# Macaron layer: routed feed-forward, causal attention and second routed feed-forward

A Trainium2 kernel in raw Bass, and a series of changes to it. Each change is traced through the code, then its result is given.

The kernel takes 16 chunks of 512 tokens through a routed eight-expert feed-forward block, a 16-head attention block and a second routed feed-forward block, each after a layer normalisation. `steps(c)` returns one list of steps per phase, and every engine walks that list and runs its own part of each step, so work of neighbouring chunks overlaps; phases 2 to 13 run in a hardware loop, two phases per trip. TensorE writes `up_ps`, `down_ps`, `score_ps`, `o_ps` and `shared_ps` in PSUM; VectorE and ScalarE read them, GpSimd computes the normalisation scales and splits `k`, and SP issues the DMAs. Counting semaphores order the engines: almost every wait inside a phase names a total computed from the chunk, call, tile or head, and `SHARED_AT` numbers the users of the one `shared_ps` bank.

## The inputs

The reference program's inputs, by name, type and shape:

~~~text
L0_attn_x: float32 [32, 256, 128]
L0_attn_Wq: float32 [128, 128]
L0_attn_bq: float32 [128]
L0_attn_Wk: float32 [128, 128]
L0_attn_bk: float32 [128]
L0_attn_Wv: float32 [128, 128]
L0_attn_bv: float32 [128]
L0_attn_Wo: float32 [128, 128]
L0_attn_bo: float32 [128]
L0_ffn_Wr: float32 [128, 8]
L0_ffn_br: float32 [8]
L0_ffn_W1: float32 [8, 128, 256]
L0_ffn_b1: float32 [8, 256]
L0_ffn_W2: float32 [8, 256, 128]
L0_ffn_b2: float32 [8, 128]
~~~

## The kernel

This version passes the check below. Parts that the changes do not touch are left out, as marked.

~~~python
import concourse.bass as bass
from concourse import mybir
from contextlib import ExitStack
F32 = mybir.dt.float32
F32R = mybir.dt.float32r
BF16 = mybir.dt.bfloat16
ALU = mybir.AluOpType
ACT = mybir.ActivationFunctionType
AX = mybir.AxisListType
P = 128
D = 128
T = 256
B = 32
CH = 512
TT = CH // P
NC = B * T // CH
H, HD = 16, 8
E, HID = 8, 256
EPS = 1e-5
QSCALE = 1.0 / float(HD) ** 0.5
PIECES = 6
ROWS_QK = PIECES * HD
ROWS_A = ROWS_QK + 2
ROWS_B = ROWS_A + 3
HSLOT = 16
LOOP_FROM, LOOP_TO = 2, 14
def call_ff1(k):
    return k if k < 2 else 2 * k - 2
def call_ff2(k):
    return 2 * k + 3 if k < NC - 2 else 16 + k
def steps(c):
    def there(k):
        return 0 <= k < NC
    att_b = {19: [0], 20: [1], 21: [2], 22: [3, 4], 23: [5], 24: [6], 25: [7, 8], 26: [9], 27: [10],
# ... lines 35 to 38 left out
    for k in range(32):
# ... lines 40 to 59 left out
        if there(c - 1):
            if k == 1:
                out.append(("pv", c - 1, 3))
                out.append(("seed_x2", c - 1))
            if 3 <= k <= 6:
                out.append(("normalise", c - 1, k - 3))
            if k == 7:
                out.append(("transpose_o", c - 1))
            if k == 8:
                out.append(("project_o", c - 1))
                out.append(("ln", 2, c - 1))
            if k == 10:
                out.append(("transpose_x", 2, c - 1))
            if k == 11:
                out.append(("route", 2, c - 1))
            if k == 13:
                out.append(("transpose_g", 2, c - 1))
            if k == 14:
                out.append(("bias_down", 2, c - 1))
        if there(c) and k == 16:
            out.append(("send_max", c))
        if there(c + 1):
            if k == 18:
                out.append(("ln", 0, c + 1))
            if k == 20:
                out.append(("transpose_x", 0, c + 1))
            if k == 21:
                out.append(("project_q", c + 1))
            if k == 22:
                out.append(("project_k", c + 1))
            if k == 23:
                out.append(("project_v", c + 1))
        if there(c + 2):
            if k == 24:
                out.append(("ln", 1, c + 2))
            if k == 26:
                out.append(("transpose_x", 1, c + 2))
            if k == 27:
                out.append(("route", 1, c + 2))
            if k == 29:
                out.append(("transpose_g", 1, c + 2))
            if k == 30:
                out.append(("bias_down", 1, c + 2))
    return out
SHARED = ("normalise", "transpose_o", "project_o", "transpose_x", "route", "transpose_g", "bias_down",
          "send_max", "project_q", "project_k", "project_v")
SHARED_AT = {s: n for n, s in enumerate(s for c in range(-2, NC + 2) for s in steps(c) if s[0] in SHARED)}
def macaron_kernel(nc, x, wq, bq, wk, bk, wv, bv, wo, bo, wr, br, w1, b1, w2, b2,
# ... lines 108 to 110 left out
    with ExitStack() as ctx:
        def sb(name, shape, dt=F32):
            return ctx.enter_context(nc.sbuf_tensor(name, shape, dt))
        def sem(name):
            return ctx.enter_context(nc.semaphore(name))
# ... lines 116 to 184 left out
        up_ps = ctx.enter_context(nc.psum_tensor("up_ps", [P, 2, CH], F32))
        down_ps = ctx.enter_context(nc.psum_tensor("down_ps", [P, 2, TT, D], F32))
        score_ps = ctx.enter_context(nc.psum_tensor("score_ps", [P, 2, CH], F32))
        o_ps = ctx.enter_context(nc.psum_tensor("o_ps", [P, CH], F32))
        shared_ps = ctx.enter_context(nc.psum_tensor("shared_ps", [P, CH], F32))
# ... lines 190 to 211 left out
        ksplit = sem("ksplit")
        qk_out = sem("qk_out")
        qk_in = sem("qk_in")
        max_filled = sem("max_filled")
        max_taken = sem("max_taken")
        max_step = sem("max_step")
        max_in = sem("max_in")
        exp_filled = sem("exp_filled")
        exp_done = sem("exp_done")
        pv_filled = sem("pv_filled")
        o_copied = sem("o_copied")
        rec_done = sem("rec_done")
        held = sem("held")
        x2_seeded = sem("x2_seeded")
        LOADS = 26
        GATE_STEPS, SPLIT_STEPS, MAX_STEPS = 10, 4, 5
        block = ctx.enter_context(nc.Block())
        class Phase:
            def __init__(self, c, i=None):
                self.c, self.i = c, i
            def count(self, f):
                if self.i is None:
                    return f(0)
                return f(0) + self.i * (f(2) - f(0))
        def phases(eng, body):
            for c in range(-2, LOOP_FROM):
                body(Phase(c))
            with eng.Fori(0, (LOOP_TO - LOOP_FROM) // 2) as i:
                for c in range(LOOP_FROM, LOOP_FROM + 2):
                    body(Phase(c, i))
            for c in range(LOOP_TO, NC + 2):
                body(Phase(c))
        def shared_count(ph, s):
            def f(o):
                at = s[:-1] + (s[-1] + o,) if s[0] in ("transpose_x", "route", "transpose_g", "bias_down", "transpose_o",
                                                       "project_o", "send_max", "project_q", "project_k",
                                                       "project_v") else (s[0], s[1] + o, s[2])
                return SHARED_AT[at] + 1
            return ph.count(f)
        def call(which, k):
            return call_ff1(k) if which == 1 else call_ff2(k)
        def hold(eng):
            eng.sem_inc(held, 1)
        def ln_count(ph, which, k, per):
            return ph.count(lambda o: per * (k + o if which == 0 else call(which, k + o)))
        @block.sync
        def _(sp):
            for dst, src in ((w1_f[:, :], w1), (w2_sb[:, :, :, :], w2), (b1_sb[:, :], b1), (b2_sb[:, :], b2),
                             (wr_sb[:, :], wr), (br_bc[:, :], br.partition_broadcast(P)),
                             (wqk_f[:, 0, :], wq), (wqk_f[:, 1, :], wk), (wv_sb[:, :], wv), (wo_sb[:, :], wo),
                             (bq_sb[:, :], bq), (bk_sb[:, :], bk), (bv_bc[:, :], bv.partition_broadcast(P)),
                             (bo_bc[:, :], bo.partition_broadcast(P)), (id_f[:, :], ident), (id_b[:, :], ident_b),
                             (mask_sb[:, :], mask_b), (tri_sb[:, :, :].rearrange("p e f -> p (e f)"),
                                                       tri.partition_broadcast(P))):
                sp.dma_start(dst, src).then_inc(loaded, 16)
            for st, rows in ((q_st, qrows), (k_st, krows)):
                sp.dma_start(st[0][ROWS_QK:64, :, :], rows).then_inc(loaded, 16)
            for st, rows in ((q_st, qrows), (k_st, krows)):
                for i, a in ((0, 1), (1, 0), (1, 1)):
                    sp.dma_start(st[i][64 * a + ROWS_QK:64 * a + 64, :, :], rows).then_inc(loaded, 16)
            for k in range(2):
                sp.dma_start(x_in[:, k, :, :], x_v[k]).then_inc(x_loaded[k], 16)
            def body(ph):
                for s in steps(ph.c):
                    if s[0] == "load_x":
                        k = s[1]
                        sp.wait_ge(shared_emptied, shared_count(ph, ("bias_down", 1, k - 2)))
                        hold(sp)
                        sp.dma_start(x_in[:, k % 2, :, :], x_v[ph.count(lambda o: k + o)])\
                            .then_inc(x_loaded[k % 2], 16)
                    if s[0] == "store":
                        k = s[1]
                        sp.wait_ge(down_added, ph.count(lambda o: 16 * call_ff2(k + o) + 16))
                        hold(sp)
                        sp.dma_start(out_v[ph.count(lambda o: k + o)], y_out[:, k % 2, :, :])\
                            .then_inc(out_stored[k % 2], 16)
                    if s[0] == "send_max":
                        c = s[1]
                        sp.wait_ge(shared_emptied, shared_count(ph, s))
                        hold(sp)
                        for a in range(2):
                            for piece in range(3):
                                row = 64 * a + ROWS_A + piece
                                src = piece * H + a * (H // 2)
                                sp.dma_start(q_st[c % 2][row:row + 1, :, :], mx_t[src:src + H // 2, :])\
                                    .then_inc(max_in, 16)
                    if s[0] == "project_v":
                        c = s[1]
                        sp.wait_ge(qsplit, ph.count(lambda o: SPLIT_STEPS * (c + o + 1)))
                        hold(sp)
                        for z, part, dup in ((zq, q_part, False), (zk, k_part, True)):
                            if dup:
                                sp.wait_ge(ksplit, ph.count(lambda o: SPLIT_STEPS * (c + o + 1)))
                                hold(sp)
                                src = (part[:, 0:1, :].broadcast_to([P, 3, CH]),
                                       part[:, 1:2, :].broadcast_to([P, 2, CH]), part[:, 2:3, :])
                            else:
                                src = (part[:, 0:3, :], part[:, 0:2, :], part[:, 0:1, :])
                            for (r0, r1), sr in zip(((0, 3), (3, 5), (5, 6)), src):
                                sp.dma_start(z[c % 2, :, r0:r1, :], sr).then_inc(qk_out, 16)
                        sp.wait_ge(qk_out, ph.count(lambda o: 96 * (c + o + 1)))
                        hold(sp)
                        if c >= 2:
                            sp.wait_ge(exp_filled, ph.count(lambda o: H * (c + o - 1)))
                            hold(sp)
                        for z, st in ((zq, q_st), (zk, k_st)):
                            zr = z[c % 2].rearrange("(t a d) r n -> a (d r) t n", a=2, d=HD)
                            for a in range(2):
                                sp.dma_start(st[c % 2][64 * a:64 * a + ROWS_QK, :, :], zr[a]).then_inc(qk_in, 16)
            phases(sp, body)
            for k in range(2):
                sp.wait_ge(out_stored[k], 16 * NC // 2)
        @block.gpsimd
        def _(pool):
            for st in v_st:
                nc.gpsimd.memset(st[:, :, :, :], 0.0)
            nc.gpsimd.memset(minus_half[:, :], -0.5).then_inc(cleared, 1)
            pool.wait_ge(cleared, 1)
            for st in v_st:
                last = nc.gpsimd.memset(st[:, :, :, HD:HD + 1], 1.0)
            last.then_inc(cleared, 1)
            pool.wait_ge(loaded, 16 * LOADS)
            def body(ph):
                for s in steps(ph.c):
                    if s[0] == "ln":
                        which, k = s[1], s[2]
                        m = min(which, 1)
                        pool.wait_ge(moments_done[m], ln_count(ph, which, k, TT) + TT)
                        hold(pool)
                        nc.gpsimd.tensor_scalar(var_eps[:, m, :], mv[:, m, :, 1], EPS, None, ALU.add)\
                            .then_inc(var_done[m], 1)
                        pool.wait_ge(var_done[m], ln_count(ph, which, k, 1) + 1)
                        nc.gpsimd.tensor_tensor(rstd[:, m, :], var_eps[:, m, :], minus_half[:, :], ALU.pow)\
                            .then_inc(rstd_done[m], 1)
                    if s[0] == "seed_x2":
                        c = s[1]
                        pool.wait_ge(down_added, ph.count(lambda o: 16 * call_ff1(c + o) + 16))
                        if c >= 2:
                            pool.wait_ge(shared_emptied, shared_count(ph, ("bias_down", 2, c - 2)))
                        nc.gpsimd.tensor_tensor(x2[:, c % 2, :, :], x1[:, c % 2, :, :],
                                                bo_bc[:, :].unsqueeze(1).broadcast_to([P, TT, D]), ALU.add)\
                            .then_inc(x2_seeded, 1)
                    if s[0] == "project_k":
                        c = s[1]
                        def step(n):
                            return ph.count(lambda o: SPLIT_STEPS * (c + o) + n)
                        pool.wait_ge(shared_emptied, shared_count(ph, s))
                        if c >= 1:
                            pool.wait_ge(qk_out, ph.count(lambda o: 96 * (c + o)))
                        hold(pool)
                        nc.gpsimd.tensor_copy(k_part[:, 0, :], k_f[:, :]).then_inc(ksplit, 1)
                        pool.wait_ge(ksplit, step(1))
                        nc.gpsimd.tensor_tensor(k_rest[:, :], k_f[:, :], k_part[:, 0, :], ALU.subtract)\
                            .then_inc(ksplit, 1)
                        pool.wait_ge(ksplit, step(2))
                        hold(pool)
                        nc.gpsimd.tensor_copy(k_part[:, 1, :], k_rest[:, :]).then_inc(ksplit, 1)
                        pool.wait_ge(ksplit, step(3))
                        nc.gpsimd.tensor_tensor(k_part[:, 2, :], k_rest[:, :], k_part[:, 1, :], ALU.subtract)\
                            .then_inc(ksplit, 1)
            phases(pool, body)
        @block.scalar
        def _(act):
            act.wait_ge(loaded, 16 * LOADS)
            act.wait_ge(weights_split, 5)
            def body(ph):
                for s in steps(ph.c):
                    if s[0] == "up":
                        which, k, t = s[1:]
                        tile = ph.count(lambda o: HSLOT * call(which, k + o) + t)
                        act.wait_ge(up_filled, tile + 1)
                        if HSLOT * call(which, k) + t >= 4:
                            act.wait_ge(down_filled, tile - t % 2 - 2)
                        nc.scalar.activation(hid[:, t % 4, :], up_ps[:, t % 2, :], ACT.Relu,
                                             bias=b1_sb[:, t:t + 1]).then_inc(up_relued, 1)
                    if s[0] == "score_exp":
# ... lines 388 to 391 left out
                        nc.scalar.activation(prob[:, h % 8, :, :, :].rearrange("p b s n -> p b (s n)"),
                                             score_ps[:, :, 0:3 * P], ACT.Exp).then_inc(exp_done, 1)
                    if s[0] == "pv":
                        c, g = s[1], s[2]
# ... lines 396 to 399 left out
                    if s[0] == "transpose_x":
# ... lines 401 to 406 left out
                        elif call(which, k) >= 1:
                            act.wait_ge(xsplit[1], ph.count(lambda o: 2 * call(which, k + o)))
                        nc.scalar.activation(xt[:, m, :], shared_ps[:, :], ACT.Copy).then_inc(shared_emptied, 1)
                    if s[0] == "route":
                        which, k = s[1], s[2]
                        act.wait_ge(gate_step, ph.count(lambda o: GATE_STEPS * call(which, k + o) + 2))
                        nc.scalar.activation(expd[:, :, :], below[:, :, :], ACT.Exp).then_inc(gate_exp, 1)
                    if s[0] == "transpose_g":
# ... lines 415 to 442 left out
        def _(dve):
            dve.wait_ge(loaded, 16 * LOADS)
            w1_hi_f, w1_hi_r = w1_hi[:, :].bitcast(F32), w1_hi[:, :]
            nc.vector.tensor_copy(w1_hi_r, w1_f[:, :]).then_inc(weights_split, 1)
# ... lines 447 to 452 left out
            def body(ph):
                for s in steps(ph.c):
                    if s[0] == "down":
                        which, k, t = s[1:]
                        e, half = t // 2, t % 2
                        n = call(which, k)
                        acc = x1 if which == 1 else y_out
                        at = ph.count(lambda o: HSLOT * call(which, k + o) + t)
                        dve.wait_ge(down_filled, at + 1)
                        if e >= 1:
                            dve.wait_ge(down_added, at - 1)
                        elif half == 0:
                            dve.wait_ge(shared_emptied, shared_count(ph, ("bias_down", which, k)))
                        for tt in (2 * half, 2 * half + 1):
                            last = nc.vector.scalar_tensor_tensor(
                                out=acc[:, k % 2, tt, :], in0=down_ps[:, half, tt % 2, :],
                                scalar=gates[:, n % 2, tt, e:e + 1], in1=acc[:, k % 2, tt, :],
                                op0=ALU.mult, op1=ALU.add)
                        last.then_inc(down_added, 1)
                    if s[0] == "ln":
                        which, k = s[1], s[2]
                        m = min(which, 1)
                        src = (x1, x_in, x2)[which]
                        if which == 0:
                            dve.wait_ge(down_added, ph.count(lambda o: 16 * call_ff1(k + o) + 16))
                        elif which == 1:
                            dve.wait_ge(x_loaded[k % 2], ph.count(lambda o: 16 * ((k + o) // 2 + 1)))
                        else:
                            dve.wait_ge(shared_emptied, shared_count(ph, ("project_o", k)))
                        for tt in range(TT):
                            nc.vector.bn_stats(stats[:, m, tt, :], src[:, k % 2, tt, :]).then_inc(stats_done[m], 1)
                        dve.wait_ge(stats_done[m], ln_count(ph, which, k, TT) + TT)
                        first = k == 0 and which < 2
                        if not first:
                            dve.wait_ge(rstd_done[m], ln_count(ph, which, k, 1))
                        hold(dve)
                        for tt in range(TT):
                            nc.vector.bn_aggr(mv[:, m, tt, :], stats[:, m, tt, :]).then_inc(moments_done[m], 1)
                        dve.wait_ge(rstd_done[m], ln_count(ph, which, k, 1) + 1)
                        dve.wait_ge(moments_done[m], ln_count(ph, which, k, TT) + TT)
                        if which == 0 and k >= 1:
                            dve.wait_ge(shared_filled, shared_count(ph, ("transpose_x", 0, k - 1)))
                        elif which > 0 and not first:
                            dve.wait_ge(xsplit[1], ph.count(lambda o: 2 * call(which, k + o)))
                        for tt in range(TT):
                            nc.vector.tensor_scalar(xn[:, m, tt, :], src[:, k % 2, tt, :], mv[:, m, tt, 0:1],
                                                    rstd[:, m, tt:tt + 1], ALU.subtract, ALU.mult)\
                                .then_inc(xn_done[m], 1)
                    if s[0] == "transpose_x":
# ... lines 502 to 508 left out
                        else:
                            n = call(which, k)
                            hi, lo = xf_hi[:, n % 2, :], xf_lo[:, n % 2, :]
                            if n >= 2:
                                dve.wait_ge(up_filled, ph.count(lambda o: HSLOT * (call(which, k + o) - 1)))
                        nc.vector.tensor_copy(hi, xt[:, m, :]).then_inc(xsplit[m], 1)
                        dve.wait_ge(xsplit[m], ln_count(ph, which, k, 2) + 1)
                        nc.vector.tensor_tensor(lo, xt[:, m, :], hi.bitcast(F32), ALU.subtract)\
                            .then_inc(xsplit[m], 1)
                    if s[0] == "route":
                        which, k = s[1], s[2]
                        n = call(which, k)
                        def step(j):
                            dve.wait_ge(gate_step, ph.count(lambda o: GATE_STEPS * call(which, k + o) + j))
                        dve.wait_ge(shared_filled, shared_count(ph, s))
                        if n >= 1:
                            dve.wait_ge(gate_exp, ph.count(lambda o: call(which, k + o)))
                        nc.vector.tensor_tensor(logit[:, :, :],
                                                shared_ps[:, 0:TT * E].rearrange("p (t e) -> p t e", e=E),
# ... lines 528 to 550 left out
                        step(7)
                        dve.wait_ge(gate_exp, ph.count(lambda o: call(which, k + o) + 1))
                        nc.vector.scalar_tensor_tensor(out=chosen[:, :, :], in0=rank[:, :, :], scalar=1.5,
                                                       in1=expd[:, :, :], op0=ALU.is_lt, op1=ALU.mult)\
# ... lines 555 to 577 left out
                        def step(j):
                            dve.wait_ge(qsplit, ph.count(lambda o: SPLIT_STEPS * (c + o) + j))
# ... lines 580 to 603 left out
                        last.then_inc(shared_emptied, 1)
                    if s[0] == "score_max":
                        c, h = s[1], s[2]
                        dve.wait_ge(max_filled, ph.count(lambda o: H * (c + o) + h + 1))
                        if c >= 1 and h == 0:
                            dve.wait_ge(max_step, ph.count(lambda o: MAX_STEPS * (c + o - 1) + 1))
                        nc.vector.tensor_reduce(out=mx[:, 1::2, h], in_=score_ps[:, :, P:3 * P], op=ALU.max, axis=AX.X)
                        nc.vector.tensor_reduce(out=mx[:, 0::2, h], in_=score_ps[:, :, 0:P], op=ALU.max, axis=AX.X)\
                            .then_inc(max_taken, 1)
                    if s[0] == "send_max":
                        c = s[1]
                        def step(j):
                            dve.wait_ge(max_step, ph.count(lambda o: MAX_STEPS * (c + o) + j))
                        dve.wait_ge(max_taken, ph.count(lambda o: H * (c + o) + H))
                        flat = neg_mx[:, :, :, :].rearrange("p t a h -> p t (a h)")
                        rest = mx_rest[:, :].rearrange("p (t h) -> p t h", h=H)
                        nc.vector.tensor_scalar(neg_mx[:, :, :, :],
                                                mx[:, :, :].rearrange("p t (h a) -> p t a h", a=2), -1.0, None,
                                                ALU.mult).then_inc(max_step, 1)
                        step(1)
                        if c >= 1:
                            dve.wait_ge(shared_filled, shared_count(ph, ("send_max", c - 1)))
                        nc.vector.tensor_copy(mx_part[:, :, 0, :], flat).then_inc(max_step, 1)
                        step(2)
# ... lines 628 to 644 left out
                    if s[0] == "project_o":
# ... lines 646 to 648 left out
                        nc.vector.tensor_tensor(x2[:, c % 2, :, :], shared_ps[:, :].rearrange("p (t d) -> p t d", d=D),
                                                x2[:, c % 2, :, :], ALU.add).then_inc(shared_emptied, 1)
            phases(dve, body)
        @block.tensor
        def _(pe):
            pe.wait_ge(loaded, 16 * LOADS)
            pe.wait_ge(weights_split, 5)
            mm, tr = nc.tensor.matmul, nc.tensor.transpose
            def three(out, hi, lo, x_hi, x_lo):
                mm(out, hi, x_hi, start=True, stop=False)
                mm(out, hi, x_lo, start=False, stop=False)
                return mm(out, lo, x_hi, start=False, stop=True)
            def body(ph):
                for s in steps(ph.c):
                    if s[0] in SHARED and SHARED_AT[s] > 0:
                        pe.wait_ge(shared_emptied, shared_count(ph, s) - 1)
                    if s[0] == "up":
                        which, k, t = s[1:]
                        n = call(which, k)
                        tile = ph.count(lambda o: HSLOT * call(which, k + o) + t)
                        if t == 0:
                            pe.wait_ge(xsplit[1], ph.count(lambda o: 2 * call(which, k + o) + 2))
                        if HSLOT * n + t >= 2:
                            pe.wait_ge(up_relued, tile - 1)
                        w = slice(t * P, (t + 1) * P)
                        three(up_ps[:, t % 2, :], w1_hi[:, w], w1_lo[:, w], xf_hi[:, n % 2, :], xf_lo[:, n % 2, :])\
                            .then_inc(up_filled, 1)
                    if s[0] == "down":
                        which, k, t = s[1:]
                        e, half = t // 2, t % 2
                        at = ph.count(lambda o: HSLOT * call(which, k + o) + t)
                        if half == 0:
                            pe.wait_ge(up_relued, at + 2)
                        if HSLOT * call(which, k) + t >= 2:
                            pe.wait_ge(down_added, at - 1)
                        for tt in (2 * half, 2 * half + 1):
                            for j in range(2):
                                last = mm(down_ps[:, half, tt % 2, :], hid[:, (2 * e + j) % 4, tt * P:(tt + 1) * P],
                                          w2_sb[:, e, j, :], start=j == 0, stop=j == 1)
                        last.then_inc(down_filled, 1)
                    if s[0] == "transpose_x":
                        which, k = s[1], s[2]
                        m = min(which, 1)
                        pe.wait_ge(xn_done[m], ln_count(ph, which, k, TT) + TT)
                        for tt in range(TT):
                            last = tr(shared_ps[:, tt * P:(tt + 1) * P], xn[:, m, tt, :], id_f[:, :])
                        last.then_inc(shared_filled, 1)
                    if s[0] == "route":
                        pe.wait_ge(shared_emptied, shared_count(ph, ("transpose_x", s[1], s[2])))
                        for tt in range(TT):
                            last = mm(shared_ps[:, tt * E:(tt + 1) * E], xt[:, 1, tt * P:(tt + 1) * P], wr_sb[:, :],
                                      start=True, stop=True)
                        last.then_inc(shared_filled, 1)
                    if s[0] == "transpose_g":
                        which, k = s[1], s[2]
                        n = call(which, k)
                        pe.wait_ge(gates_done, ph.count(lambda o: call(which, k + o) + 1))
                        hold(pe)
                        for tt in range(TT):
# ... lines 708 to 714 left out
                    if s[0] in ("project_q", "project_k"):
                        c, j = s[1], int(s[0] == "project_k")
                        pe.wait_ge(xsplit[0], ph.count(lambda o: 2 * (c + o) + 2))
                        three(shared_ps[:, :], wqk_hi[:, j, :], wqk_lo[:, j, :], xa_hi[:, :], xa_lo[:, :])\
                            .then_inc(shared_filled, 1)
# ... lines 720 to 724 left out
                    if s[0] == "score_max":
                        c, h = s[1], s[2]
                        if h == 0:
                            pe.wait_ge(qk_in, ph.count(lambda o: 64 * (c + o + 1)))
                            if c >= 1:
                                pe.wait_ge(exp_done, ph.count(lambda o: H * (c + o)))
                        else:
                            pe.wait_ge(max_taken, ph.count(lambda o: H * (c + o) + h))
                        rows = slice(64 * (h % 2), 64 * (h % 2) + ROWS_A)
                        q, k = q_st[c % 2], k_st[c % 2]
# ... lines 735 to 742 left out
                    if s[0] == "send_max":
                        c = s[1]
                        pe.wait_ge(max_step, ph.count(lambda o: MAX_STEPS * (c + o + 1)))
                        hold(pe)
                        for tt in range(TT):
                            last = tr(shared_bf[0:3 * H, tt * P:(tt + 1) * P], mx_part[:, tt, :, :], id_b[:, :])
                        last.then_inc(shared_filled, 1)
                    if s[0] == "score_exp":
                        c, h = s[1], s[2]
                        if h == 0:
                            pe.wait_ge(max_in, ph.count(lambda o: 96 * (c + o + 1)))
                            pe.wait_ge(max_taken, ph.count(lambda o: H * (c + o) + H))
                        else:
                            pe.wait_ge(exp_done, ph.count(lambda o: H * (c + o) + h))
                        rows = slice(64 * (h % 2), 64 * (h % 2) + ROWS_B)
                        q, k = q_st[c % 2], k_st[c % 2]
                        for b in range(2):
                            for j, cols in ((0, slice(0, 2 * P)), (1, slice(2 * P, 3 * P))):
                                mm(score_ps[:, b, cols], k[rows, h // 2, b * T + j * P:b * T + (j + 1) * P],
                                   q[rows, h // 2, b * T + j * P:(b + 1) * T], start=True, stop=False)
                                last = mm(score_ps[:, b, cols.start:cols.start + P], mask_sb[:, :], id_b[:, :],
                                          start=False, stop=True)
                        last.then_inc(exp_filled, 1)
                    if s[0] == "pv":
                        c, g = s[1], s[2]
                        pe.wait_ge(exp_done, ph.count(lambda o: H * (c + o) + 4 * g + 4))
                        if 4 * c + g >= 1:
                            pe.wait_ge(o_copied, ph.count(lambda o: 4 * (c + o) + g))
                        for b in range(2):
                            for j in range(2):
                                for hh in range(4):
                                    h = 4 * g + hh
                                    p = prob[:, h % 8, b, 0:2, :] if j == 0 else prob[:, h % 8, b, 2:3, :]
                                    last = mm(o_ps[32 * hh:32 * hh + 32, b * T + j * P:(b + 1) * T],
                                              v_st[c % 2][:, 2 * b + j, h, :], p, start=j == 0, stop=j == 1)
                        last.then_inc(pv_filled, 1)
                    if s[0] == "normalise":
                        c, tt = s[1], s[2]
                        if tt == 0:
                            pe.wait_ge(o_copied, ph.count(lambda o: 4 * (c + o) + 4))
                        for g in range(4):
                            last = tr(shared_ps[:, g * P:(g + 1) * P], o_t[:, g, tt * P:(tt + 1) * P], id_f[:, :])
# ... lines 785 to 795 left out
def kernel(L0_attn_x, L0_attn_Wq, L0_attn_bq, L0_attn_Wk, L0_attn_bk, L0_attn_Wv, L0_attn_bv, L0_attn_Wo,
# ... lines 797 to 819 left out
    pos = np.tile(np.arange(T, dtype=np.float32), 2)
# ... lines 821 to 827 left out
    for name, arr in a.items():
        arrays[name + "_dram"] = arr
        args.append(nc.dram_tensor(name + "_dram", arr.shape, mybir.dt.from_np(arr.dtype), kind="ExternalInput").ap())
    for name in ("zq", "zk"):
        args.append(nc.dram_tensor(name, [2, P, PIECES, CH], BF16, kind="Internal").ap())
    args.append(nc.dram_tensor("out_dram", [B * T, D], F32, kind="ExternalOutput").ap())
# ... lines 834 to 837 left out
~~~

## The check

Each version is built for the chip and then run in the instruction-level simulator with its race detector on. The run must end, and the outputs must be finite and agree with the reference within bounds. A version can fail by a data race (a PSUM bank conflict among them), a semaphore race, a deadlock, NaN or inf, wrong values, a read of memory that it has not written, or a refusal by the build. The simulator fills memory that was never written with NaN and refuses most reads of bytes that still belong to an earlier tile.

## Change 1, to the kernel above

~~~diff
--- before.py
+++ after.py
@@ -218,10 +218,10 @@
         max_in = sem("max_in")
         exp_filled = sem("exp_filled")
         exp_done = sem("exp_done")
+        causal_done = sem("causal_done")
         pv_filled = sem("pv_filled")
         o_copied = sem("o_copied")
         rec_done = sem("rec_done")
-        held = sem("held")
         x2_seeded = sem("x2_seeded")
         LOADS = 26
         GATE_STEPS, SPLIT_STEPS, MAX_STEPS = 10, 4, 5
@@ -251,7 +251,7 @@
         def call(which, k):
             return call_ff1(k) if which == 1 else call_ff2(k)
         def hold(eng):
-            eng.sem_inc(held, 1)
+            eng.wait_ge(loaded, 16 * LOADS)
         def ln_count(ph, which, k, per):
             return ph.count(lambda o: per * (k + o if which == 0 else call(which, k + o)))
         @block.sync
@@ -288,7 +288,6 @@
                     if s[0] == "send_max":
                         c = s[1]
                         sp.wait_ge(shared_emptied, shared_count(ph, s))
-                        hold(sp)
                         for a in range(2):
                             for piece in range(3):
                                 row = 64 * a + ROWS_A + piece
@@ -298,11 +297,9 @@
                     if s[0] == "project_v":
                         c = s[1]
                         sp.wait_ge(qsplit, ph.count(lambda o: SPLIT_STEPS * (c + o + 1)))
-                        hold(sp)
                         for z, part, dup in ((zq, q_part, False), (zk, k_part, True)):
                             if dup:
                                 sp.wait_ge(ksplit, ph.count(lambda o: SPLIT_STEPS * (c + o + 1)))
-                                hold(sp)
                                 src = (part[:, 0:1, :].broadcast_to([P, 3, CH]),
                                        part[:, 1:2, :].broadcast_to([P, 2, CH]), part[:, 2:3, :])
                             else:
@@ -310,10 +307,8 @@
                             for (r0, r1), sr in zip(((0, 3), (3, 5), (5, 6)), src):
                                 sp.dma_start(z[c % 2, :, r0:r1, :], sr).then_inc(qk_out, 16)
                         sp.wait_ge(qk_out, ph.count(lambda o: 96 * (c + o + 1)))
-                        hold(sp)
                         if c >= 2:
                             sp.wait_ge(exp_filled, ph.count(lambda o: H * (c + o - 1)))
-                            hold(sp)
                         for z, st in ((zq, q_st), (zk, k_st)):
                             zr = z[c % 2].rearrange("(t a d) r n -> a (d r) t n", a=2, d=HD)
                             for a in range(2):
@@ -369,6 +364,15 @@
                         pool.wait_ge(ksplit, step(3))
                         nc.gpsimd.tensor_tensor(k_part[:, 2, :], k_rest[:, :], k_part[:, 1, :], ALU.subtract)\
                             .then_inc(ksplit, 1)
+                    if s[0] == "score_exp":
+                        c, h = s[1], s[2]
+                        pool.wait_ge(exp_done, ph.count(lambda o: H * (c + o) + h + 1))
+                        hold(pool)
+                        for seg in (0, 2):
+                            diag = prob[:, h % 8, :, seg, :]
+                            last = nc.gpsimd.affine_select(out=diag, in_=diag, compare_op=ALU.is_ge, fill=0.0, base=0,
+                                                           pattern=[[0, 2], [1, P]], channel_multiplier=-1)
+                        last.then_inc(causal_done, 1)
             phases(pool, body)
         @block.scalar
         def _(act):
@@ -465,7 +469,7 @@
                             dve.wait_ge(shared_emptied, shared_count(ph, ("bias_down", which, k)))
                         for tt in (2 * half, 2 * half + 1):
                             last = nc.vector.scalar_tensor_tensor(
-                                out=acc[:, k % 2, tt, :], in0=down_ps[:, half, tt % 2, :],
+                                out=acc[:, k % 2, tt, :], in0=down_ps[:, e % 2, tt, :],
                                 scalar=gates[:, n % 2, tt, e:e + 1], in1=acc[:, k % 2, tt, :],
                                 op0=ALU.mult, op1=ALU.add)
                         last.then_inc(down_added, 1)
@@ -679,11 +683,11 @@
                         at = ph.count(lambda o: HSLOT * call(which, k + o) + t)
                         if half == 0:
                             pe.wait_ge(up_relued, at + 2)
-                        if HSLOT * call(which, k) + t >= 2:
-                            pe.wait_ge(down_added, at - 1)
+                            if HSLOT * call(which, k) + t >= 4:
+                                pe.wait_ge(down_added, at - 2)
                         for tt in (2 * half, 2 * half + 1):
                             for j in range(2):
-                                last = mm(down_ps[:, half, tt % 2, :], hid[:, (2 * e + j) % 4, tt * P:(tt + 1) * P],
+                                last = mm(down_ps[:, e % 2, tt, :], hid[:, (2 * e + j) % 4, tt * P:(tt + 1) * P],
                                           w2_sb[:, e, j, :], start=j == 0, stop=j == 1)
                         last.then_inc(down_filled, 1)
                     if s[0] == "transpose_x":
@@ -758,14 +762,12 @@
                         q, k = q_st[c % 2], k_st[c % 2]
                         for b in range(2):
                             for j, cols in ((0, slice(0, 2 * P)), (1, slice(2 * P, 3 * P))):
-                                mm(score_ps[:, b, cols], k[rows, h // 2, b * T + j * P:b * T + (j + 1) * P],
-                                   q[rows, h // 2, b * T + j * P:(b + 1) * T], start=True, stop=False)
-                                last = mm(score_ps[:, b, cols.start:cols.start + P], mask_sb[:, :], id_b[:, :],
-                                          start=False, stop=True)
+                                last = mm(score_ps[:, b, cols], k[rows, h // 2, b * T + j * P:b * T + (j + 1) * P],
+                                          q[rows, h // 2, b * T + j * P:(b + 1) * T], start=True, stop=True)
                         last.then_inc(exp_filled, 1)
                     if s[0] == "pv":
                         c, g = s[1], s[2]
-                        pe.wait_ge(exp_done, ph.count(lambda o: H * (c + o) + 4 * g + 4))
+                        pe.wait_ge(causal_done, ph.count(lambda o: H * (c + o) + 4 * g + 4))
                         if 4 * c + g >= 1:
                             pe.wait_ge(o_copied, ph.count(lambda o: 4 * (c + o) + g))
                         for b in range(2):
~~~

The change masks `prob` with `affine_select` on GpSimd instead of a mask matmul, indexes `down_ps` by expert parity with one `down_added` wait per expert, and redefines or removes `hold`. Two things are to be checked: whether TensorE's writes to a `down_ps` bank stay ordered against VectorE's reads of that bank, and whether every instruction that `hold` preceded is still ordered by its remaining waits.

One value of the second index of `down_ps` spans `TT * D` = 512 fp32, one 2 KiB bank. With `e % 2` there, both halves of an expert share a bank: step t = 0 writes `tt` 0 and 1, step t = 1 writes `tt` 2 and 3. TensorE's `down_added` wait stands under `if half == 0:`. Its `at - 2` covers expert e - 2, the bank's previous user, but step t = 1 has no wait.

In call 0, VectorE's step 0 waits for `down_filled` at 1 and for `bias_down`, which concerns `shared_ps`, then reads `tt` 0 and 1. Neither wait covers TensorE's step 1, which writes the same bank. By the PSUM page of the Trainium skill, such a write and read collide even at disjoint columns. The two are unordered.

`hold` is harmless: `loaded` reaches 16 * 26 = 416 from DMAs that SP issues before its body, and every `wait_ge` that stood before a removed call remains. The diff also takes the mask away ahead of `Exp`, but attention on chunk 0 follows `ln` 0, which needs `down_added` at 16.

Verdict: it fails with a data race.

Result: the version failed with a data race.

~~~text
PsumBankConflict: PSUM bank conflict (core 0): DVE READ(down_ps) and the earlier PE WRITE(down_ps) both use PSUM bank 2, partitions 0-31, and nothing orders them: the earlier instruction is PE instruction #36 and engine DVE is only synchronized with PE instructions through #29. Two engines may not access one 2048-byte PSUM bank within the same 32-partition quadrant at the same time, reads included and whether or not their bytes overlap (here partitions 0-127 on PE and 0-127 on DVE): the bank is one single-ported RAM per partition and the hardware does not arbitrate. On trn2 the NEFF runs to completion and NRT reports TRAINIUM_NC_ERROR_TYPE_PSUM_COLLISION (NRT_EXEC_COMPLETED_WITH_ERR, code 1004), a colliding read can return corrupted data and a colliding Activation or DVE write is mostly dropped; measured for every pairing of a PE write, an Activation read or write and a DVE read or write in one block, clean across quadrants and across banks. Order the two with a semaphore wait, or put them on different banks. (neuron-cc's scheduler fences such pairs, in a pass concourse does not run; Tile serializes the accesses to each PSUM bank.)
[cut]
~~~

## Change 2, to the kernel above

~~~diff
--- before.py
+++ after.py
@@ -218,6 +218,7 @@
         max_in = sem("max_in")
         exp_filled = sem("exp_filled")
         exp_done = sem("exp_done")
+        causal_done = sem("causal_done")
         pv_filled = sem("pv_filled")
         o_copied = sem("o_copied")
         rec_done = sem("rec_done")
@@ -288,7 +289,6 @@
                     if s[0] == "send_max":
                         c = s[1]
                         sp.wait_ge(shared_emptied, shared_count(ph, s))
-                        hold(sp)
                         for a in range(2):
                             for piece in range(3):
                                 row = 64 * a + ROWS_A + piece
@@ -302,7 +302,6 @@
                         for z, part, dup in ((zq, q_part, False), (zk, k_part, True)):
                             if dup:
                                 sp.wait_ge(ksplit, ph.count(lambda o: SPLIT_STEPS * (c + o + 1)))
-                                hold(sp)
                                 src = (part[:, 0:1, :].broadcast_to([P, 3, CH]),
                                        part[:, 1:2, :].broadcast_to([P, 2, CH]), part[:, 2:3, :])
                             else:
@@ -310,10 +309,8 @@
                             for (r0, r1), sr in zip(((0, 3), (3, 5), (5, 6)), src):
                                 sp.dma_start(z[c % 2, :, r0:r1, :], sr).then_inc(qk_out, 16)
                         sp.wait_ge(qk_out, ph.count(lambda o: 96 * (c + o + 1)))
-                        hold(sp)
                         if c >= 2:
                             sp.wait_ge(exp_filled, ph.count(lambda o: H * (c + o - 1)))
-                            hold(sp)
                         for z, st in ((zq, q_st), (zk, k_st)):
                             zr = z[c % 2].rearrange("(t a d) r n -> a (d r) t n", a=2, d=HD)
                             for a in range(2):
@@ -369,6 +366,15 @@
                         pool.wait_ge(ksplit, step(3))
                         nc.gpsimd.tensor_tensor(k_part[:, 2, :], k_rest[:, :], k_part[:, 1, :], ALU.subtract)\
                             .then_inc(ksplit, 1)
+                    if s[0] == "score_exp":
+                        c, h = s[1], s[2]
+                        pool.wait_ge(exp_done, ph.count(lambda o: H * (c + o) + h + 1))
+                        hold(pool)
+                        for seg in (0, 2):
+                            diag = prob[:, h % 8, :, seg, :]
+                            last = nc.gpsimd.affine_select(out=diag, in_=diag, compare_op=ALU.is_ge, fill=0.0, base=0,
+                                                           pattern=[[0, 2], [1, P]], channel_multiplier=-1)
+                        last.then_inc(causal_done, 1)
             phases(pool, body)
         @block.scalar
         def _(act):
@@ -465,7 +471,7 @@
                             dve.wait_ge(shared_emptied, shared_count(ph, ("bias_down", which, k)))
                         for tt in (2 * half, 2 * half + 1):
                             last = nc.vector.scalar_tensor_tensor(
-                                out=acc[:, k % 2, tt, :], in0=down_ps[:, half, tt % 2, :],
+                                out=acc[:, k % 2, tt, :], in0=down_ps[:, e % 2, tt, :],
                                 scalar=gates[:, n % 2, tt, e:e + 1], in1=acc[:, k % 2, tt, :],
                                 op0=ALU.mult, op1=ALU.add)
                         last.then_inc(down_added, 1)
@@ -758,14 +764,12 @@
                         q, k = q_st[c % 2], k_st[c % 2]
                         for b in range(2):
                             for j, cols in ((0, slice(0, 2 * P)), (1, slice(2 * P, 3 * P))):
-                                mm(score_ps[:, b, cols], k[rows, h // 2, b * T + j * P:b * T + (j + 1) * P],
-                                   q[rows, h // 2, b * T + j * P:(b + 1) * T], start=True, stop=False)
-                                last = mm(score_ps[:, b, cols.start:cols.start + P], mask_sb[:, :], id_b[:, :],
-                                          start=False, stop=True)
+                                last = mm(score_ps[:, b, cols], k[rows, h // 2, b * T + j * P:b * T + (j + 1) * P],
+                                          q[rows, h // 2, b * T + j * P:(b + 1) * T], start=True, stop=True)
                         last.then_inc(exp_filled, 1)
                     if s[0] == "pv":
                         c, g = s[1], s[2]
-                        pe.wait_ge(exp_done, ph.count(lambda o: H * (c + o) + 4 * g + 4))
+                        pe.wait_ge(causal_done, ph.count(lambda o: H * (c + o) + 4 * g + 4))
                         if 4 * c + g >= 1:
                             pe.wait_ge(o_copied, ph.count(lambda o: 4 * (c + o) + g))
                         for b in range(2):
~~~

The change moves the causal mask from a matmul to `affine_select` on `prob`, indexes `down_ps` by `e % 2` and `tt` under the existing waits, and drops some `hold(sp)` calls. Two things are to be checked: whether `pv` reads each `prob` slot only after both its diagonal blocks are masked, and whether no engine reads a `down_ps` bank while TensorE writes it.

Per head, GpSimd runs `affine_select` for `seg` 0 and 2, the two diagonal blocks, and the second carries `.then_inc(causal_done, 1)`. Each Q7 core finishes its share of one instruction before the next, and completion needs all eight cores. One count therefore means both blocks are masked, and `pv` waits for 16c + 4g + 4, its group's last head included.

TensorE still writes `down_ps[:, half, tt % 2, :]`, so in each bank only the slots 0 and 1. VectorE now reads `down_ps[:, e % 2, tt, :]`. In call 0, expert 0, step t = 0 reads slots 0 and 1 of the first bank, which are written. Step t = 1 has `tt` 2 and 3: it waits for `down_filled` at 2, then reads slot 2 of the first bank, while its data lie in the second. Slot 2 was never written.

TensorE's step t = 2 also writes the first bank once `down_added` is 1, unordered against that read; the unwritten read needs no such partner. `Exp` without the mask comes later, behind `down_added` at 16.

Verdict: it reads memory that it has not written, or goes out of bounds.

Result: the version read memory that it had not written, or went out of bounds.

~~~text
RuntimeError: Attempt to read data for psum tensor down_ps (id: 2) accessed memory that's uninitialized
~~~

## Change 3, to the kernel above

~~~diff
--- before.py
+++ after.py
@@ -67,7 +67,9 @@
                 out.append(("transpose_o", c - 1))
             if k == 8:
                 out.append(("project_o", c - 1))
-                out.append(("ln", 2, c - 1))
+                out.append(("ln_stats", 2, c - 1))
+            if k == 9:
+                out.append(("ln_apply", 2, c - 1))
             if k == 10:
                 out.append(("transpose_x", 2, c - 1))
             if k == 11:
@@ -77,10 +79,14 @@
             if k == 14:
                 out.append(("bias_down", 2, c - 1))
         if there(c) and k == 16:
+            out.append(("split_max", c))
+        if there(c) and k == 17:
             out.append(("send_max", c))
         if there(c + 1):
             if k == 18:
-                out.append(("ln", 0, c + 1))
+                out.append(("ln_stats", 0, c + 1))
+            if k == 19:
+                out.append(("ln_apply", 0, c + 1))
             if k == 20:
                 out.append(("transpose_x", 0, c + 1))
             if k == 21:
@@ -91,7 +97,9 @@
                 out.append(("project_v", c + 1))
         if there(c + 2):
             if k == 24:
-                out.append(("ln", 1, c + 2))
+                out.append(("ln_stats", 1, c + 2))
+            if k == 25:
+                out.append(("ln_apply", 1, c + 2))
             if k == 26:
                 out.append(("transpose_x", 1, c + 2))
             if k == 27:
@@ -333,7 +341,7 @@
             pool.wait_ge(loaded, 16 * LOADS)
             def body(ph):
                 for s in steps(ph.c):
-                    if s[0] == "ln":
+                    if s[0] == "ln_stats":
                         which, k = s[1], s[2]
                         m = min(which, 1)
                         pool.wait_ge(moments_done[m], ln_count(ph, which, k, TT) + TT)
@@ -469,7 +477,7 @@
                                 scalar=gates[:, n % 2, tt, e:e + 1], in1=acc[:, k % 2, tt, :],
                                 op0=ALU.mult, op1=ALU.add)
                         last.then_inc(down_added, 1)
-                    if s[0] == "ln":
+                    if s[0] == "ln_stats":
                         which, k = s[1], s[2]
                         m = min(which, 1)
                         src = (x1, x_in, x2)[which]
@@ -488,6 +496,10 @@
                         hold(dve)
                         for tt in range(TT):
                             nc.vector.bn_aggr(mv[:, m, tt, :], stats[:, m, tt, :]).then_inc(moments_done[m], 1)
+                    if s[0] == "ln_apply":
+                        which, k = s[1], s[2]
+                        m = min(which, 1)
+                        src = (x1, x_in, x2)[which]
                         dve.wait_ge(rstd_done[m], ln_count(ph, which, k, 1) + 1)
                         dve.wait_ge(moments_done[m], ln_count(ph, which, k, TT) + TT)
                         if which == 0 and k >= 1:
@@ -610,7 +622,7 @@
                         nc.vector.tensor_reduce(out=mx[:, 1::2, h], in_=score_ps[:, :, P:3 * P], op=ALU.max, axis=AX.X)
                         nc.vector.tensor_reduce(out=mx[:, 0::2, h], in_=score_ps[:, :, 0:P], op=ALU.max, axis=AX.X)\
                             .then_inc(max_taken, 1)
-                    if s[0] == "send_max":
+                    if s[0] == "split_max":
                         c = s[1]
                         def step(j):
                             dve.wait_ge(max_step, ph.count(lambda o: MAX_STEPS * (c + o) + j))
~~~

The change splits `ln` into `ln_stats` and `ln_apply` one slot apart, and moves VectorE's `send_max` work into `split_max`, with `send_max` one slot later. Two things are to be checked: whether `first`, assigned in `ln_stats`, has the right value when `ln_apply` reads it, and whether the new order leaves no engine waiting on a step queued behind its own wait.

VectorE assigns `first` in `ln_stats` and reads it in `ln_apply`, inside one call of `body`. `steps` puts each pair in one phase, at slots 8 and 9, 18 and 19, 24 and 25. The `ln_stats` last run before an `ln_apply` therefore has the same `which` and `k`, and `first` is that step's value; `m` and `src` are set again.

VectorE's `ln_apply` waits for `rstd_done`. GpSimd raises it in `ln_stats`, after the four `moments_done` counts of VectorE's `bn_aggr`, all earlier in the list. TensorE waits for `xn_done` in `transpose_x`, at slots 10, 20 and 26, each one slot after the `ln_apply`.

`split_max` keeps slot 16. It waits for `max_taken`, raised by VectorE's own `score_max` steps, and for TensorE's `send_max` of chunk c - 1, a phase back. `send_max` at slot 17 waits for the five `max_step` counts made at 16. `SHARED_AT` is computed from `steps`, so its totals follow the list, and `att_b` places head 0 at slot 19, after `send_max`. Every such wait points backwards, and the diff removes no wait.

Verdict: it passes the check.

Result: the version passed the check.
